# A change to a kernel

A Trainium2 kernel in raw Bass. Each change is traced through the code before it is run; then its result is given, and at the end why.

## The inputs

From the reference program:

~~~python
kernel_name = 'mk_vit_tower_cls_d2_tok_img1024_r4_02f7ba'
~~~

The reference program's inputs, by name, type and shape:

~~~text
x: float32 [64, 64, 64, 3]
cls_tok: float32 [1, 1, 256]
L0_tok_W: float32 [768, 256]
L0_attn_W_qkv: float32 [768, 256]
L0_attn_b_qkv: float32 [768]
L0_attn_W_out: float32 [256, 256]
L0_attn_b_out: float32 [256]
L0_ffn_in_proj_w: float32 [768, 256]
L0_ffn_in_proj_b: float32 [768]
L0_ffn_out_proj_w: float32 [256, 256]
L0_ffn_out_proj_b: float32 [256]
L0_ffn_gate_w: float32 [8, 256]
L0_ffn_gate_b: float32 [8]
L0_ffn_expert_w: float32 [8, 256, 256]
L0_ffn_expert_b: float32 [8, 256]
L0_ffn_ln1_w: float32 [256]
L0_ffn_ln1_b: float32 [256]
L0_ffn_ln2_w: float32 [256]
L0_ffn_ln2_b: float32 [256]
L1_attn_w_gate: float32 [256, 4]
L1_attn_w_q: float32 [256, 128]
L1_attn_w_k: float32 [4, 256, 128]
L1_attn_w_v: float32 [4, 256, 256]
L1_attn_w_gk1: float32 [4, 256, 16]
L1_attn_w_gk2: float32 [4, 16, 128]
L1_attn_b_gk: float32 [4, 128]
L1_attn_w_ks: float32 [256, 128]
L1_attn_w_vs: float32 [256, 256]
L1_attn_w_gk1s: float32 [256, 16]
L1_attn_w_gk2s: float32 [16, 128]
L1_attn_b_gks: float32 [128]
L1_attn_w_g: float32 [256, 256]
L1_attn_w_o: float32 [256, 256]
L1_attn_norm_w: float32 [64]
L1_ffn_Wr: float32 [256, 8]
L1_ffn_Wg: float32 [8, 256, 512]
L1_ffn_Wu: float32 [8, 256, 512]
L1_ffn_Wd: float32 [8, 512, 256]
L1_ffn_Sg: float32 [256, 512]
L1_ffn_Su: float32 [256, 512]
L1_ffn_Sd: float32 [512, 256]
~~~

## The kernel

This version passes the check below. Parts that the changes do not touch are left out, as marked.

~~~python
from contextlib import ExitStack
import concourse.bass as bass
from concourse import mybir
F32 = mybir.dt.float32
BF16 = mybir.dt.bfloat16
U32 = mybir.dt.uint32
ALU = mybir.AluOpType
ACT = mybir.ActivationFunctionType
AX = mybir.AxisListType
B, PATCHES, S = 64, 16, 17
E = 256
KC = E // 128
# ... lines 13 to 15 left out
TOK = SEQS * S
# ... lines 17 to 24 left out
PAIRM = MEM // 2
NE1, FF = 8, 512
EPS = 1e-5
# ... lines 28 to 78 left out
ARENA = {"tok": WIDTH["tok"], "patches": 2 * FC * TOK, "l0": WIDTH["l0"], "l0f": WIDTH["l0f"], "area0": AREA,
         "l1": WIDTH["l1"]}
EARLY = sum(w for k, w in ARENA.items() if k != "l1") // EW
FREED = 2
TAIL_TILES = 4
AHEAD = 4
WIDE = FF // 128 * TOK
def view(ap, off, *dims):
    return bass.AP(ap.tensor, ap.offset + off, [list(ap.ap[0])] + [list(d) for d in dims])
PLACES = {
    "pe": {
        "begin_first": (165.5, 414, 568.8, 641, 701.5),
        "front_first": (-440.7, -354.8, -310.1, -260.6, -258.5, -159, -132.9, -109, -77.5, -65.7, -61.1, -5, 20.8, 24.3, 51.7,
                        62.2, 117.2, 160.3, 204, 213.9, 231.6, 247.6, 270.2, 270.2, 309.9, 387.2),
        "back": (-258.9, -258.9, -258.9, -249.8, -233.7, -181.3, -128, -101.8, -30.8, -14.1, 15, 36, 36.6, 39, 41.4,
                 65, 108.8, 118.8, 124, 124, 142.4, 153.1, 196.7, 213.4, 239.1, 259.3),
        "begin": (339.6, 474.3, 523.5, 555.1, 747.1),
        "front": (-516.4, -308.9, -234.9, -226.4, -185, -159.9, -122.1, -20.5, 16.1, 27.5, 41.6, 79.5, 91.3, 161.1,
                  198.9, 220.4, 221.2, 234.4, 278.7, 279.9, 284.8, 311.2, 340.5, 375.7, 402.9, 440.3),
        "route": (298.7, 319.7, 392.8),
        "back_mid": (-271.6, -204, -181.9, -178.8, -176.2, -116.4, -73.1, -57.9, -47.5, 22.8, 67.4, 70.2, 70.2, 70.2, 75.1,
                     87.3, 113.9, 129.5, 150.7, 152.8, 164.9, 166.6, 215.3, 230.5, 246.8, 255.1),
        "front_last": (-584.8, -530.6, -220.5, -176.9, -138.1, -125.6, -68.2, -34.3, 56.3, 62.9, 100.5, 135.7, 135.7, 223.2,
                       234.7, 234.8, 237, 237, 242.9, 248.4, 261.7, 323, 350.3, 457.1, 516, 537.6),
        "route_mid": (286.5, 295.4, 409.9),
        "back_last": (-108.2, -108.2, -95, -88.8, -76.3, -71.9, -62, -59.3, -59.3, -49.3, -42.9, -39.5, -36.2, -33.1, -32.4,
                      -20.4, -6.3, -6.3, -6.2, -5.8, -5.2, -3.8, -1.2, 23.9, 52.5, 56),
        "route_last": (87, 117, 165.4),
# ... lines 107 to 142 stand in the diff
    "dve": {
        "begin_first": (603.9, 615, 795, 816.9),
        "front_first": (-531.3, -500.6, -461.8, -360.3, -217.4, -190.6, -150.3, -144.5, -144.5, -132.2, -102.6, -83, -27.5,
                        0.5, 22.1, 93.4, 236.5, 277.4, 320.1, 405.7, 456.4, 490.7, 638.5, 736.6, 787.2, 935.2),
        "back": (-452.2, -363.3, -300.6, -297.6, -249.6, -204, -176.9, -104.7, -6.2, 44.6, 126.7, 158, 193.8, 231.5,
                 313.7, 324.2),
        "begin": (551.7, 592.3, 707.7, 782),
        "front": (-487.4, -423.5, -387, -300, -250.7, -232.3, -196.9, -144.5, -92.8, 26.4, 56.1, 91.4, 119.4, 128.5,
                  183.9, 226.6, 274.7, 305, 425.2, 427, 438.6, 541.3, 577.4, 637.7, 679.4, 799.5),
        "route": (504.6, 527.9, 619),
        "back_mid": (-454.2, -439.3, -413.8, -339.5, -235.5, -130.4, -109.7, -97.9, -91.9, -52.8, -37.5, 31.5, 223.5,
                     334.9, 440.1, 497.4),
        "front_last": (-536.5, -485.1, -463.8, -422.2, -355.2, -289.1, -217.1, -127.5, -79.8, -44, 11.7, 20.2, 69.6, 71.3,
                       76.1, 100.6, 290.6, 320.1, 338.5, 534.1, 732.1, 750.8, 820.8, 858.3, 1063.2, 1141.2),
        "route_mid": (619.4, 653.6, 843.8),
        "back_last": (-124, -108.5, -106.4, -106.4, -79.6, -44.6, -39.7, -4.1, -2.6, 24, 25.7, 25.7, 38.7, 59.9, 113.4,
                      170.2),
        "route_last": (170.3, 170.3, 252.3),
        "shared": (-71.4, -58.6, -35, -20, 23, 25.8, 29.6, 87.4, 105.6, 131.5, 170.2, 357.2),
    },
}
class Steps:
    def __init__(self, eng, sem):
        self.eng, self.sem, self.n = eng, sem, 0
    def mark(self, ins):
        ins.then_inc(self.sem, 1)
        self.n += 1
    def wait(self):
        self.eng.wait_ge(self.sem, self.n)
    def end(self):
        self.wait()
        self.eng.sem_clear(self.sem)
# ... lines 175 to 184 left out
def in_turn(*parts):
    for p in parts:
        yield from p
def placed(places, half):
    for n, _ in enumerate(half):
        yield places[n]
def all_groups(eng, name, begin, front, back, route, shared, once=lambda: None):
    at = PLACES[name]
    b = lambda u, i, key="begin": placed(at[key], begin(u, i))
    f = lambda u, i, key="front": placed(at[key], front(u, i))
    k = lambda u, i, key="back": placed(at[key], back(u, i))
    r = lambda u, i, key="route": placed(at[key], route(u, i))
    weave(b(0, 0, "begin_first"))
    once()
    weave(f(0, 0, "front_first"), b(1, 0, "begin_first"))
# ... lines 200 to 202 left out
    weave(k(0, PAIRS - 1, "back_mid"), f(1, PAIRS - 1, "front_last"), r(0, PAIRS - 1, "route_mid"))
    weave(in_turn(k(1, PAIRS - 1, "back_last"), r(1, PAIRS - 1, "route_last")), placed(at["shared"], shared()))
def tower_kernel(nc, xp_d, packs_d, masks_d, experts_d, xs_d, out_d):
    with ExitStack() as ctx, ExitStack() as phase1:
        def keep(name, shape, dt=F32):
            return ctx.enter_context(nc.sbuf_tensor(name, shape, dt))
        def sb(name, shape, dt=F32):
            return phase1.enter_context(nc.sbuf_tensor(name, shape, dt))
        def sem(name):
            return ctx.enter_context(nc.semaphore(name))
        PS = [ctx.enter_context(nc.psum_tensor(f"ps{u}", [128, 4, 512], F32)) for u in (0, 1)]
        pack = {"route": keep("pack_route", [128, WIDTH["route"]])}
        h_all = keep("h_all", [128, GROUPS, E])
        held = keep("held", [128, NE1])
        xn_row = [keep(f"xn_row{u}", [128, E + MARKS]) for u in (0, 1)]
        row_u = [keep(f"row_u{u}", [128, 2], U32) for u in (0, 1)]
        xT_all = keep("xT_all", [128, KC * GROUPS * TOK])
        arena = keep("arena", [128, SLOTS * EW])
        used = 0
        for k, w in ARENA.items():
            pack[k] = arena[:, used:used + w]
            used += w
        area = sb("area", [128, AREA])
        pack["gk"] = area[:, 0:WIDTH["gk"]]
        xp = [pack["patches"][:, u * FC * TOK:(u + 1) * FC * TOK] for u in (0, 1)]
        C = {}
        for k, parts in PACKS.items():
            at = 0
            for name, w in parts:
                C[name] = pack[k][:, at:at + w]
                at += w
# ... lines 234 to 240 stand in the diff
        xn = [t[:, 0:E] for t in xn_row]
        xa = two("xa", [128, E])
        hb = two("hb", [128, E])
        xT = two("xT", [128, 4 * TOK])
        xTs = two("xT_by_step", [128, KC * 128])
        vS = two("v_padded", [128, H0 * 32])
        rdT = two("rdenT", [128, 2 * TOK])
        cT = two("cT", [128, TOK])
        qS, kS = two("q_shared", [128, TOK]), two("k_shared", [128, TOK])
        vsh = two("v_shared", [128, E])
        gs = two("silu_g", [128, E])
        ohT = two("combineT", [128, PAIRM * TOK])
        qM = two("q_mem", [128, MEM * SLOT])
        kM = two("k_mem", [128, MEM * SLOT])
        vM = two("v_mem", [128, PAIRM * E])
# ... lines 256 to 262 stand in the diff
        ssum, rsum = two("ssum", [128, 1]), two("rsum", [128, 1])
        mxh = two("mxh", [128, H0])
        nbq = [sb(f"minus_bq{k}", [128, KC]) for k in (0, 1)]
        c0, c1, cw = two("c0", [128, 8]), two("c1", [128, 8]), two("cw", [128, 8])
        mxp = two("mxp", [128, 8])
        p12, rp = two("p12", [128, 1]), two("rp", [128, 1])
        rt, w2, t9, s1, vd, code = (two(n, [128, 4]) for n in ("rt", "w2", "t9", "s1", "vd", "code"))
        ms, mse, rs4 = (two(n, [128, 4]) for n in ("ms", "mse", "rs4"))
        chose, both, place = two("chose", [128, 2 * NE1]), two("both", [128, NE1]), two("place", [128, NE1])
        pc, psum, rps = two("pc", [128, 2]), two("psum", [128, 1]), two("rps", [128, 1])
        row_f = two("row_f", [128, 2])
        U = [pack["area0"], area]
        SC = H0 * TOK
        dA = [U[u][:, 0:SC] for u in (0, 1)]
        kPT = [U[u][:, SC:2 * SC] for u in (0, 1)]
        qT = [U[u][:, 2 * SC:2 * SC + 2 * TOK] for u in (0, 1)]
        pT = [U[u][:, SC:2 * SC] for u in (0, 1)]
        rr = [U[u][:, SC:SC + E] for u in (0, 1)]
        rq = [U[u][:, SC + E:SC + 2 * E] for u in (0, 1)]
        acc = [U[u][:, 0:E] for u in (0, 1)]
        xg = [U[u][:, 0:512] for u in (0, 1)]
        OH = [U[u][:, 1024:1280] for u in (0, 1)]
        OHw = [U[u][:, 1280:1536] for u in (0, 1)]
        az = [U[u][:, 1536:1536 + DECAYS] for u in (0, 1)]
        qMh = [U[u][:, QM_AT:QS_AT] for u in (0, 1)]
        qSh = [U[u][:, QS_AT:EG_AT] for u in (0, 1)]
        egs = [U[u][:, EG_AT:AREA] for u in (0, 1)]
# ... lines 290 to 306 left out
        pool_ready = sem("pool_ready")
        own_f = {e: sem(f"{e}_front_step") for e in ("dve", "act")}
        own_b = {e: sem(f"{e}_back_step") for e in ("dve", "act")}
        stats, rstd_ready, norm = (
            {"a": sem(f"{n}_begin"), "f": sem(f"{n}_front"), "b": sem(f"{n}_back")} for n in (
                "stats", "rstd_ready", "norm"))
# ... lines 313 to 334 left out
        def nth(i, k, per_half, u):
            return i * (2 * per_half) + (u * per_half + k + 1)
# ... lines 337 to 339 left out
        ROOTS = 4
# ... lines 341 to 344 left out
        def _(sp):
# ... lines 346 to 354 left out
            sp.wait_ge(pool_ready, 3)
# ... lines 356 to 367 left out
            sp.wait_ge(stats["a"], nth(PAIRS - 1, 0, 1, 1))
# ... lines 369 to 379 left out
        def _(pe):
            mm, tp = nc.tensor.matmul, nc.tensor.transpose
            pe.wait_ge(landed["start"], 32)
            def turn(u, tk, half, blocks, bank=3):
                for c, s in enumerate(blocks):
                    last = tp(PS[u][:, bank, c * TOK:c * TOK + tk], s, C["turner"][:tk, :tk])
                last.then_inc(turned[half], 1)
# ... lines 387 to 408 left out
            def begin(u, i):
# ... lines 410 to 428 left out
            def front(u, i):
                tk = tokens(u, i)
                for k in (0, 1):
# ... lines 432 to 471 left out
                    for c in range(KC):
                        yield
                        pe.wait_ge((pt_act, pt_dve)[c], nth(i, k, 2, u))
                        for half in (0, 1):
                            for q in range(4):
                                hd = 8 * c + 2 * q + half
                                last = mm(PS[u][32 * q:32 * q + 32, 1, c * TOK:c * TOK + tk], C["ones_by_half"][:tk, half * 32:(half + 1) * 32],
                                          pT[u][:tk, hd * TOK:hd * TOK + tk], start=(half == 0), stop=(half == 1))
                        if c == KC - 1:
                            last.then_inc(rden, 1)
                        for half in (0, 1):
                            for q in range(4):
                                hd = 8 * c + 2 * q + half
                                last = mm(PS[u][32 * q:32 * q + 32, 0, c * TOK:c * TOK + tk], vS[u][:tk, hd * 32:(hd + 1) * 32],
                                          pT[u][:tk, hd * TOK:hd * TOK + tk], start=(half == 0), stop=(half == 1))
# ... lines 487 to 513 left out
            def back(u, i):
# ... lines 515 to 699 left out
                                  arena[:, 2 * KC * FF + f * E:2 * KC * FF + (f + 1) * E], start=(f == 0), stop=(f == FF // 128 - 1))
                    last.then_inc(sh_downed, 1)
                yield
                gated(0)
                yield
                upped(0)
                for n in range(1, TAIL_TILES):
                    yield
                    gated(n)
                    yield
                    downed(n - 1)
                    yield
                    upped(n)
                yield
                downed(TAIL_TILES - 1)
            def once():
                pe.wait_ge(landed["small"], 32)
                for n in range(GATES * KC):
                    j, c = divmod(n, KC)
                    last = mm(PS[1][:, n // 4, n % 4 * 128:(n % 4 + 1) * 128], C["wgk1T"][:LOW, j * E + c * 128:j * E + (c + 1) * 128],
                              C["wgk2"][:LOW, j * 128:(j + 1) * 128], start=True, stop=True)
                last.then_inc(fused, 1)
            all_groups(pe, "pe", begin, front, back, route, shared, once)
        @block.scalar
        def _(act):
            A = nc.scalar.activation
            nc.scalar.preload_act_table_set("natural_log_exp_and_others")
            act.wait_ge(landed["l0"], 16)
# ... lines 728 to 739 stand in the diff
                for n in (0, 1):
                    last = A(qT[u][:, n * TOK:n * TOK + tk], PS[u][:, 0, n * TOK:n * TOK + tk],
# ... lines 742 to 747 stand in the diff
            def front(u, i):
                tk = tokens(u, i)
                own = Steps(act, own_f["act"])
                for k in (0, 1):
                    if k == 1:
                        yield
                        copy_turn(u, "f", nth(i, 0, TF, u)).then_inc(turn_copied["f"], 1)
                        yield
                        act.wait_ge(x_kept[u], i + 1)
                        copy_turn(u, "f", nth(i, 1, TF, u), bank=0, to=2).then_inc(turn_copied["f"], 1)
                        yield from copy_q(u, tk, i, 1)
                    for b in range(4):
                        yield
                        act.wait_ge(maxed, nth(i, 4 * k + b, 8, u))
                        for hd in range(4 * b, 4 * b + 4):
                            last = A(dA[u][:tk, hd * TOK:hd * TOK + tk], PS[u][:tk, hd // 4, (hd % 4) * TOK:(hd % 4) * TOK + tk],
                                     ACT.Exp, scale=-1.0, bias=mxh[u][:tk, hd:hd + 1])
                        last.then_inc(exped, 1)
                    yield
                    act.wait_ge(p_turned, nth(i, 2 * k, 4, u))
                    turned_heads = [512, 2], [TOK, 4], [1, tk]
                    A(view(pT[u][:tk], 0, [4 * TOK, 2], [TOK, 4], [1, tk]), view(PS[u][:tk, 0, :], 0, *turned_heads), ACT.Copy).then_inc(pt_act, 1)
                    yield
                    act.wait_ge(rden, nth(i, k, 2, u))
                    rd = view(rdT[u][:], 0, [TOK, KC], [1, tk])
# ... lines 773 to 778 stand in the diff
                softmax_exp(u, tk, "f", nth(i, 0, 1, u), NE0, pr)
# ... lines 780 to 785 stand in the diff
                seqs = tk // S
                own = Steps(act, own_b["act"])
                def sigmoid_parts(g, dst):
                    own.mark(A(dst, g, ACT.Abs))
                    own.wait()
                    own.mark(A(dst, dst, ACT.Exp, scale=-1.0))
                    own.wait()
                    A(dst, dst, ACT.Ln, bias=1.0).then_inc(sig_out, 1)
                    yield
                    act.wait_ge(sig_in, nth(i, 0, 1, u))
                    A(dst, dst, ACT.Exp).then_inc(sig_out, 1)
                yield
                copy_turn(u, "b", nth(i, 0, TB, u)).then_inc(turn_copied["b"], 1)
                A(view(xTs[u][:], 0, [128, KC], [SEQS, S], [1, seqs]), view(PS[u][:, 3, :], 0, [TOK, KC], [1, S], [S, seqs]),
                  ACT.Copy).then_inc(by_step, 1)
                yield
                softmax_exp(u, tk, "b", nth(i, 0, 2, u), MEM, pr)
                yield
                act.wait_ge(gate["b"], nth(i, 0, 2, u))
                A(gs[u][:tk, :], PS[u][:tk, 1, 0:E], ACT.Copy).then_inc(g_copied, 1)
                yield
                act.wait_ge(sh_prod, nth(i, 0, 1, u))
                A(qS[u][:], PS[u][:, 2, 0:TOK], ACT.Copy, scale=QSCALE1)
                A(kS[u][:], PS[u][:, 2, TOK:2 * TOK], ACT.Copy).then_inc(sh_copied, 1)
                yield
                act.wait_ge(vs_prod, nth(i, 0, 1, u))
                A(vsh[u][:TOK, :], PS[u][:TOK, 3, 0:E], ACT.Copy).then_inc(sh_copied, 1)
                yield
                act.wait_ge(g_copied, nth(i, 0, 1, u))
                yield from sigmoid_parts(gs[u][:tk, :], egs[u][:tk, :])
# ... lines 816 to 823 left out
                A(qM[u][:], PS[u][:, 1, 0:256], ACT.Copy, scale=QSCALE1)
# ... lines 825 to 829 left out
                own.mark(A(az[u], az[u], ACT.Exp, scale=-1.0))
                own.wait()
                A(az[u], az[u], ACT.Ln, bias=1.0).then_inc(lned, 1)
                yield
                act.wait_ge(vm_prod, nth(i, 0, 1, u))
                A(vM[u][:], PS[u][:, 2, :], ACT.Copy).then_inc(qm_copied, 1)
                def mem_exp(mp):
                    act.wait_ge(exponents, nth(i, mp, PAIRM, u))
                    for side in (0, 1):
                        m = 2 * mp + side
                        last = A(U[u][:, m * MCOLS:(m + 1) * MCOLS], PS[u][:, side, 0:MCOLS], ACT.Exp, scale=1.0 / GATE_NORM)
                    last.then_inc(dexped_m, 1)
                def sh_exp(b, bank):
                    lo, hi = S_BANKS[b]
                    act.wait_ge(sh_exponents, nth(i, b, SB, u))
                    A(U[u][:, lo:hi], PS[u][:, bank, 0:hi - lo], ACT.Exp, scale=1.0 / GATE_NORM).then_inc(dexped, 1)
                yield
                mem_exp(0)
                yield
                sh_exp(0, 2)
                yield
                sh_exp(1, 3)
                yield
                mem_exp(1)
                yield
                sh_exp(2, 2)
                yield
                act.wait_ge(om_prod, nth(i, 0, 1, u))
# ... lines 858 to 863 stand in the diff
                yield
                copy_turn(u, "b", nth(i, 2, TB, u), bank=1, to=2).then_inc(turn_copied["b"], 1)
                yield
                softmax_exp(u, tk, "b", nth(i, 1, 2, u), NE1, pr)
            def shared():
                for n in range(TAIL_TILES):
                    e, g = sh_e[n % 2], PS[0][:, 3 * (n % 2), 0:WIDE]
                    yield
                    act.wait_ge(sh_gated, n + 1)
                    A(e, g, ACT.Abs).then_inc(sh_act, 1)
                    act.wait_ge(sh_act, 2 * n + 1)
                    A(e, e, ACT.Exp, scale=-1.0).then_inc(sh_act, 1)
                    act.wait_ge(sh_act, 2 * n + 2)
                    A(e, e, ACT.Ln, bias=1.0).then_inc(sh_logged, 1)
                    yield
                    act.wait_ge(sh_low, n + 1)
                    A(e, e, ACT.Exp).then_inc(sh_sig, 1)
            def once():
                act.wait_ge(fused, 1)
                for b in range(2):
                    A(wgk[:, b * 512:(b + 1) * 512], PS[1][:, b, :], ACT.Copy)
                A(wgk[:, 1024:GATES * KC * 128], PS[1][:, 2, 0:GATES * KC * 128 - 1024], ACT.Copy).then_inc(fuse_copied, 1)
            all_groups(act, "act", begin, front, back, route, shared, once)
        @block.gpsimd
        def _(pool):
            G = nc.gpsimd
            for u in UU:
                G.memset(vS[u][:], 0.0)
                G.memset(lg4[u][:], FAR)
# ... lines 893 to 898 stand in the diff
            G.memset(held[:], -1.0).then_inc(pool_ready, 1)
            pool.wait_ge(landed["start"], 32)
            for n, t in enumerate((blank, *xn_row)):
                G.tensor_copy(t[:, E:], C["row_marks"][:, n * MARKS:(n + 1) * MARKS]).then_inc(pool_ready, 1)
            for u in UU:
                pool.sem_inc(xn_free[u], 1)
# ... lines 905 to 916 stand in the diff
                    yield
                    pool.wait_ge(landed["l0"], 16)
                    if k == 0:
                        pool.wait_ge(norm["a"], nth(i, 0, 1, u))
# ... lines 921 to 932 stand in the diff
                pool.wait_ge(onehot, nth(i, 0, 1, u))
                G.tensor_tensor(view(OHw[u][:tk], 0, [SLOT, MEM], [1, SLOT]), view(OH[u][:tk], 0, [SLOT, MEM], [1, SLOT]),
                                view(w2[u][:tk], 0, [1, MEM], [0, SLOT]), ALU.mult).then_inc(weighted, 1)
                yield
                pool.wait_ge(landed["late"], 32)
                pool.wait_ge(sh_copied, nth(i, 0, 2, u))
                G.tensor_tensor(view(qSh[u], 0, [H1, TOK], [1, H1]), view(qS[u][:], 0, [1, TOK], [0, H1]),
                                view(C["hsel"], 0, [0, TOK], [1, H1]), ALU.mult).then_inc(q_spread, 1)
                yield
                pool.wait_ge(qm_copied, nth(i, 0, 2, u))
                G.tensor_tensor(view(qMh[u], 0, [SLOTS_USED * H1, MEM], [H1, SLOTS_USED], [1, H1]), view(qM[u][:], 0, [SLOT, MEM], [1, SLOTS_USED], [0, H1]),
                                view(C["hsel"], 0, [0, MEM], [0, SLOTS_USED], [1, H1]), ALU.mult).then_inc(q_spread, 1)
                for p, steps in enumerate(S_PARTS):
                    at, wide = S_AT[p]
                    yield
                    pool.wait_ge(dexped, nth(i, max(p - 1, 0), SB, u))
                    e = view(U[u][:], at, [wide, len(steps)], [1, wide])
                    G.tensor_tensor(e, e, view(kS[u][:], 0, [0, len(steps)], [1, wide]), ALU.mult).then_inc(sh_pairs, 1)
                yield
                pool.wait_ge(landed["late"], 32)
                pool.wait_ge(gs_ready, nth(i, 0, 1, u))
                G.tensor_tensor(gs[u][:tk, :], gs[u][:tk, :], C["norm_w"][:tk, :], ALU.mult).then_inc(gs_scaled, 1)
# ... lines 955 to 962 stand in the diff
                pool.wait_ge(turn_copied["b"], nth(i, 2, TB, u))
                G.tensor_copy(view(xT_all[:], (2 * i + u) * TOK, [GROUPS * TOK, KC], [1, TOK]),
                              view(xT[u][:], 2 * TOK, [TOK, KC], [1, TOK])).then_inc(x_kept[u], 1)
                if (u, i) == (1, PAIRS - 1):
                    return
                pool.wait_ge(cleared, (NE1 + 1) * 16)
                pool.wait_ge(placed_rows[u], i + 2)
                for j in (0, 1):
                    G.indirect_dma_start(xs_d, bass.IndirectOffsetOnAxis(row_u[u][:tk, j:j + 1], 0),
                                         xn_row[u][:tk, :], None).then_inc(scattered[u], 16)
            all_groups(pool, "pool", begin, front, back, route, lambda: ())
        @block.vector
        def _(dve):
            V = nc.vector
            TT, TS, STT = V.tensor_tensor, V.tensor_scalar, V.scalar_tensor_tensor
            dve.wait_ge(pool_ready, 5)
            dve.wait_ge(landed["start"], 32)
            def statistics(own, u, tk, half, src):
# ... lines 981 to 993 stand in the diff
                return STT(dst[u][:tk, :], src[u][:tk, :], rstd[u][:tk, :], C[b][:tk, :], ALU.mult, ALU.add)
            def two_largest(own, u, tk, half, n, x):
                own.wait()
                own.mark(V.max(mx8[u][:tk, :], x[u][:tk, :]))
                own.wait()
                TS(d8[u][:tk, 0:n], x[u][:tk, 0:n], mx8[u][:tk, 0:1], None, ALU.subtract).then_inc(logits[half], 1)
                own.mark(V.max_index(ix[u][:tk, :], mx8[u][:tk, :], x[u][:tk, :]))
                own.wait()
                own.mark(V.tensor_copy(ixf[u][:tk, :], ix[u][:tk, 0:2]))
                own.wait()
            def inverse_sum(own, u, tk, half, value):
                dve.wait_ge(softmaxed[half], value)
                own.mark(V.reciprocal(rsum[u][:tk, :], ssum[u][:tk, :]))
            def split_keys(u, tk, i, k):
                yield
                dve.wait_ge(landed["l0"], 16)
                dve.wait_ge(qkv[k], nth(i, k, 3, u))
                for c in range(KC):
                    last = STT(view(kPT[u], 2 * c * TOK, [TOK, 2], [1, tk]), view(PS[u][:, 1, :], c * TOK, [0, 2], [1, tk]),
                               C[f"bqk{k}"][:, 2 + c:3 + c], view(C["headmask"], 0, [1, 2], [0, tk]), ALU.add, ALU.mult)
                last.then_inc(k_split[k], 1)
            def copy_v(u, tk, i, k):
                yield
                dve.wait_ge(qkv[k], nth(i, 2 - 2 * k, 3, u))
                pairs = [2 * D0, 8], [D0, 2], [1, D0]
                TT(view(vS[u][:tk], 0, [64, 8], [48, 2], [1, D0]), view(PS[u][:tk, 2, :], 0, *pairs),
                   view(C[f"bv{k}"][:tk], 0, *pairs), ALU.add).then_inc(v_copied[k], 1)
            def begin(u, i):
                own = Steps(dve, own_b["dve"])
                yield
                dve.wait_ge(tok_used[u], i + 1)
                own.mark(TT(h[u][:TOK, :], PS[u][:TOK, 2, 0:E], C["cls_rows"][:TOK, :], ALU.add))
                statistics(own, u, TOK, "a", h)
                yield
                dve.wait_ge(rstd_ready["a"], nth(i, 0, 1, u))
                normalize(u, TOK, "a", h, xa)
                own.end()
                yield from split_keys(u, TOK, i, 0)
                yield from copy_v(u, TOK, i, 0)
            def front(u, i):
                tk = tokens(u, i)
                own = Steps(dve, own_f["dve"])
                mark, wait = own.mark, own.wait
                for k in (0, 1):
                    if k == 1:
                        yield from copy_v(u, tk, i, 1)
                        yield from split_keys(u, tk, i, 1)
                    for b in range(4):
                        yield
                        dve.wait_ge(scores, nth(i, 4 * k + b, 8, u))
                        V.tensor_reduce(mxh[u][:tk, 4 * b:4 * b + 4], view(PS[u][:tk, b, :], 0, [TOK, 4], [1, tk]), AX.X, ALU.min).then_inc(maxed, 1)
                    yield
                    dve.wait_ge(p_turned, nth(i, 2 * k + 1, 4, u))
                    V.tensor_copy(view(pT[u][:tk], 8 * TOK, [4 * TOK, 2], [TOK, 4], [1, tk]),
# ... lines 1048 to 1059 left out
                    mark(TT(dst[u][:tk, :], PS[u][:tk, 1, 0:E], hb[u][:tk, :], ALU.add))
                    statistics(own, u, tk, "f", dst)
                    if k == 0:
                        yield
                        dve.wait_ge(rstd_ready["f"], nth(i, 0, ROOTS, u))
# ... lines 1065 to 1071 left out
                        TT(view(rr[u][:tk], 1, [2, 128]), view(rq[u][:tk], 1, [2, 128]), view(rr[u][:tk], 1, [2, 128]), ALU.add).then_inc(roped, 1)
                    else:
                        yield
                        dve.wait_ge(landed["late"], 32)
                        weighted_norm(own, u, tk, nth(i, 1, ROOTS, u), xn, xa, "ln1_w", "ln1_b").then_inc(norm["f"], 1)
                yield
                dve.wait_ge(gate["f"], nth(i, 0, 1, u))
                mark(TT(lg[u][:tk, :], PS[u][:tk, 0, 0:NE0], C["b_gate0"][:tk, :], ALU.add))
                two_largest(own, u, tk, "f", NE0, lg)
                mark(TS(c0[u][:tk, :], C["eight"][:tk, :], ixf[u][:tk, 0:1], None, ALU.is_equal))
                wait()
                mark(STT(c1[u][:tk, :], C["eight"][:tk, :], ixf[u][:tk, 1:2], c0[u][:tk, :], ALU.is_equal, ALU.add))
# ... lines 1084 to 1087 left out
                for j in range(4):
                    yield
                    for e in range(2):
# ... lines 1091 to 1098 left out
                        ins = STT(acc[u][:tk, :], PS[u][:tk, 1 + j % 3, e * E:(e + 1) * E], cw[u][:tk, 2 * j + e:2 * j + e + 1],
                                  (xa if (j, e) == (0, 0) else acc)[u][:tk, :], ALU.mult, ALU.add)
# ... lines 1101 to 1107 left out
                mark(TT(acc[u][:tk, :], acc[u][:tk, :], PS[u][:tk, 0, 256:512], ALU.add))
                statistics(own, u, tk, "f", acc)
                yield
                mark(weighted_norm(own, u, tk, nth(i, 2, ROOTS, u), acc, xa, "ln2_w", "ln2_b"))
                wait()
                mark(TT(h[u][:tk, :], h[u][:tk, :], xa[u][:tk, :], ALU.add))
                statistics(own, u, tk, "f", h)
                own.end()
            def back(u, i):
                tk = tokens(u, i)
                own = Steps(dve, own_b["dve"])
# ... lines 1119 to 1126 left out
                dve.wait_ge(rstd_ready["f"], nth(i, 3, ROOTS, u))
# ... lines 1128 to 1130 left out
                mark(V.tensor_copy(lg4[u][:tk, 0:MEM], PS[u][:tk, 1, E:E + MEM]))
                two_largest(own, u, tk, "b", MEM, lg4)
                mark(TS(t9[u][:tk, :], C["eight"][:tk, 0:MEM], ixf[u][:tk, 0:1], None, ALU.is_equal))
                wait()
                STT(rt[u][:tk, :], C["eight"][:tk, 0:MEM], ixf[u][:tk, 1:2], t9[u][:tk, :], ALU.is_equal, ALU.add).then_inc(routed, 1)
# ... lines 1136 to 1141 left out
                mark(V.tensor_reduce(p12[u][:tk, :], c0[u][:tk, 0:MEM], AX.X, ALU.add))
                wait()
                mark(V.reciprocal(rp[u][:tk, :], p12[u][:tk, :]))
                wait()
                mark(TS(w2[u][:tk, :], c0[u][:tk, 0:MEM], rp[u][:tk, :], None, ALU.mult))
# ... lines 1147 to 1149 left out
                mark(TS(t9[u][:tk, :], PS[u][:tk, 0, 12:16], -float(SLOTS_USED), 0.0, ALU.add, ALU.max))
# ... lines 1151 to 1155 left out
                mark(STT(code[u][:tk, :], s1[u][:tk, :], C["seq9"][:tk, :], vd[u][:tk, :], ALU.add, ALU.mult))
# ... lines 1157 to 1159 left out
                yield from sigmoid(gs[u][:tk, :], egs[u][:tk, :])
# ... lines 1161 to 1163 left out
                TT(lgz[u][:], PS[u][:, 3, 0:DECAYS], C["bgk"], ALU.add).then_inc(z_ready, 1)
# ... lines 1165 to 1197 left out
                mark(V.tensor_copy(oS[u][:tk, :], PS[u][:tk, 2, 0:E]))
# ... lines 1199 to 1201 left out
                mark(V.tensor_reduce(ms[u][:tk, :], view(sq[u][:tk], 0, [DV, H1], [1, DV]), AX.X, ALU.add))
                wait()
                TS(mse[u][:tk, :], ms[u][:tk, :], 1.0 / DV, EPS, ALU.mult, ALU.add).then_inc(rms_ms, 1)
# ... lines 1205 to 1213 left out
                TT(view(h_all[:tk], (2 * i + u) * E, [1, E]), h[u][:tk, :], PS[u][:tk, 1, 0:E], ALU.add)
                mark(TT(h[u][:tk, :], h[u][:tk, :], PS[u][:tk, 1, 0:E], ALU.add))
                statistics(own, u, tk, "b", h)
                yield
                dve.wait_ge(rstd_ready["b"], nth(i, 0, 1, u))
                normalize(u, tk, "b", h, xn)
                own.end()
            def route(u, i):
                tk = tokens(u, i)
                own = Steps(dve, own_r)
# ... lines 1224 to 1226 left out
                mark(V.tensor_copy(lg[u][:tk, :], PS[u][:tk, 0, 0:NE1]))
# ... lines 1228 to 1232 left out
                TT(both[u][:tk, :], chose[u][:tk, 0:NE1], chose[u][:tk, NE1:2 * NE1], ALU.add).then_inc(chosen, 1)
                V.tensor_copy(xn_row[u][:tk, FIRST:FIRST + 1], ixf[u][:tk, 0:1])
                yield
                inverse_sum(own, u, tk, "b", nth(i, 1, 2, u))
                mark(V.max(mxp[u][:tk, :], pr[u][:tk, :]))
                wait()
                mark(TS(pc[u][:tk, :], mxp[u][:tk, 0:2], rsum[u][:tk, :], None, ALU.mult))
# ... lines 1240 to 1242 left out
                TS(xn_row[u][:, ROW:ROW + 1], xn_row[u][:, ROW:ROW + 1], float(2 * TOK), None, ALU.add)
                mark(STT(psum[u][:tk, :], pc[u][:tk, 0:1], 1e-20, pc[u][:tk, 1:2], ALU.add, ALU.add))
                mark(TT(place[u][:tk, :], held[:tk, :], PS[u][:tk, 0, 16:16 + NE1], ALU.add))
                wait()
                mark(V.reciprocal(rps[u][:tk, :], psum[u][:tk, :]))
                mark(TT(held[:], held[:], PS[u][:, 0, 24:24 + NE1], ALU.add))
# ... lines 1249 to 1252 left out
                mark(V.tensor_reduce(row_f[u][:tk, :], chose2, AX.X, ALU.add))
                wait()
                mark(STT(row_f[u][:tk, :], ixf[u][:tk, :], float(REGION), row_f[u][:tk, :], ALU.mult, ALU.add))
                wait()
                V.tensor_copy(row_u[u][:tk, :], row_f[u][:tk, :]).then_inc(placed_rows[u], 1)
                own.end()
            def shared():
                for n in range(TAIL_TILES):
# ... lines 1261 to 1272 left out
                    TT(h_all[:TOK, n, :], h_all[:TOK, n, :], PS[0][:TOK, 2, 0:E], ALU.add).then_inc(sh_added, 1)
            all_groups(dve, "dve", begin, front, back, route, shared)
# ... lines 1275 to 1277 left out
def expert_phase(nc, ctx, PS, C, arena, w_landed, h_all, xT_all, held, xn_last, row_last, placed_last, shared_added, scattered, out_stored, experts_d, xs_d, out_d):
    def sb(name, shape, dt=F32):
        return ctx.enter_context(nc.sbuf_tensor(name, shape, dt))
    def sem(name):
        return ctx.enter_context(nc.semaphore(name))
    over, nt, tend, moved = sb("over", [128, NE1 * FULL]), *(sb(n, [128, NE1]) for n in ("nt", "tend", "moved"))
    tno, first = sb("tile_expert", [128, TILES]), sb("is_first", [128, TILES])
    weight, row_no = sb("row_weight", [128, TILES]), sb("row_no", [128, TILES], U32)
    past, tef, teu = sb("past", [128, TILES * NE1]), sb("tef", [128, TILES]), sb("teu", [128, TILES], mybir.dt.int32)
    steps_, trf, tru = sb("row_steps", [128, TILES * NE1]), sb("tile_row_f", [128, TILES]), sb("tile_row_u", [128, TILES], mybir.dt.int32)
    xs = [sb(f"xs{n}", [128, E + MARKS]) for n in range(AHEAD)]
    xsT, eg, hm, hmT, y = ([sb(f"{n}{u}", [128, w]) for u in (0, 1)]
# ... lines 1290 to 1414 left out
    def _(act):
        A = nc.scalar.activation
# ... lines 1417 to 1420 left out
        def log_part(t):
            e = inner_of(t, eg[t % 2][:])
            act.wait_ge(astep, 2 * t + 1)
            A(e, e, ACT.Exp, scale=-1.0).then_inc(astep, 1)
            act.wait_ge(astep, 2 * t + 2)
            A(e, e, ACT.Ln, bias=1.0).then_inc(logged, 1)
        def sigmoid(t):
            e = inner_of(t, eg[t % 2][:])
            act.wait_ge(lowered, t + 1)
            A(e, e, ACT.Exp).then_inc(sigmoided, 1)
# ... lines 1431 to 1433 left out
        def copy_y(t):
# ... lines 1435 to 1438 left out
            if routed(t):
                act.wait_ge(row_marked, j + 1)
                A(y[t % 2][:], PS[t % 2][:, 0, 256:512], ACT.Copy, scale=weight[:, j:j + 1]).then_inc(y_copied, 1)
# ... lines 1442 to 1459 left out
    def _(pool):
        G = nc.gpsimd
        pool.wait_ge(placed_last, PAIRS + 1)
        for j in (0, 1):
            G.indirect_dma_start(xs_d, bass.IndirectOffsetOnAxis(row_last[:LAST_TOK, j:j + 1], 0), xn_last[:LAST_TOK, :],
                                 None).then_inc(scattered[1], 16)
        pool.wait_ge(out_stored, GROUPS * 16)
        for t in range(ALL):
# ... lines 1468 to 1471 left out
            if is_shared(t):
                first, n = tokens_of(j)
                G.dma_start(out_d[first:first + n, :], y[t % 2][:n, :], accum_op=ALU.add).then_inc(y_stored[t % 2], 16)
            else:
                G.indirect_dma_start(out_d, bass.IndirectOffsetOnAxis(row_no[:, j:j + 1], 0), y[t % 2][:], None,
                                     bounds_check=B * S - 1, oob_is_err=False, compute_op=ALU.add).then_inc(y_stored[t % 2], 16)
    @block.vector
    def _(dve):
        V = nc.vector
        TT, TS, STT = V.tensor_tensor, V.tensor_scalar, V.scalar_tensor_tensor
# ... lines 1482 to 1490 left out
        link(V.tensor_reduce(nt[T, :], view(over[T], 0, [FULL, NE1], [1, FULL]), AX.X, ALU.add))
        link(V.tensor_tensor_scan(tend[T, :], C["step_e"][T, :], nt[T, :], 0.0, ALU.mult, ALU.add))
        link(TS(moved[T, :], nt[T, :], -128.0, float(REGION), ALU.mult, ALU.add))
        link(TT(view(past[T], 0, [NE1, TILES], [1, NE1]), view(C["tile_no"][T], 0, [1, TILES], [0, NE1]),
                view(tend[T], 0, [0, TILES], [1, NE1]), ALU.is_ge))
        link(V.tensor_reduce(tef[T, :], view(past[T], 0, [NE1, TILES], [1, NE1]), AX.X, ALU.add))
        link(TT(view(steps_[T], 0, [NE1, TILES], [1, NE1 - 1]), view(past[T], 0, [NE1, TILES], [1, NE1 - 1]),
                view(moved[T], 0, [0, TILES], [1, NE1 - 1]), ALU.mult))
        link(V.tensor_reduce(trf[T, :], view(steps_[T], 0, [NE1, TILES], [1, NE1 - 1]), AX.X, ALU.add))
        link(TT(trf[T, :], trf[T, :], C["tile_row"][T, :], ALU.add))
        link(TS(trf[T, :], trf[T, :], float(NE1 * REGION), None, ALU.min))
        link(V.tensor_copy(tru[T, :], trf[T, :]))
        link(TS(tno[T, :], tef[T, :], float(NE1 - 1), None, ALU.min))
        link(TS(tef[T, :], tno[T, :], 1.0, float(EW), ALU.add, ALU.mult))
        V.tensor_copy(teu[T, :], tef[T, :]).then_inc(tables, 1)
        def copy_rows(t):
# ... lines 1507 to 1509 left out
            V.tensor_copy(xsT[u][:], PS[u][:, 0, 0:256]).then_inc(r_copied, 1)
            at = slice(j, j + 1)
            V.tensor_copy(row_no[:, at], x[:, ROW:ROW + 1])
            link(STT(first[:, at], x[:, FIRST:FIRST + 1], tno[:, at], x[:, DW:DW + 1], ALU.is_equal, ALU.mult))
            TT(weight[:, at], first[:, at], x[:, W1:W1 + 1], ALU.add).then_inc(row_marked, 1)
# ... lines 1515 to 1536 left out
def _pack_arrays(inp, np):
# ... lines 1538 to 1559 left out
    half = np.arange(64) // 32
    a["ones_by_half"] = row((np.arange(64) % 32 // D0 == half).astype(f))
# ... lines 1562 to 1583 left out
    bias = np.zeros((128, PAIRM + 1, 128), f)
    bias[:, :PAIRM] = inp["L1_attn_b_gk"].reshape(PAIRM, 2, 1, 128).repeat(SLOT, 2).transpose(1, 2, 0, 3).reshape(128, PAIRM, 128)
    bias[SLOT - 1::SLOT, :PAIRM] = FAR
    bias[:TOK, PAIRM], bias[TOK, PAIRM] = inp["L1_attn_b_gks"], FAR
    a["bgk"] = bias.reshape(128, -1)
# ... lines 1589 to 1635 left out
def kernel(**inputs):
# ... lines 1637 to 1639 left out
    from concourse.bass_utils import run_bass_kernel_spmd as run
# ... lines 1641 to 1671 left out
~~~

## The check

Each version is built for the chip and then run in the instruction-level simulator with its race detector on. The run must end, and the outputs must be finite and agree with the reference within bounds. A version can fail by a data race, a semaphore race, a deadlock, NaN or inf, wrong values, a read of memory that it has not written, or a refusal by the build. The simulator fills memory that was never written with NaN and refuses most reads of bytes that still belong to an earlier tile.

## Change 1, to the kernel above

~~~diff
--- before.py
+++ after.py
@@ -107,36 +107,36 @@
         "shared": (-121.4, -121.4, -121.4, -54.4, -37.3, -8.1, 9.9, 43.2, 47.9, 54.9, 66.8, 166.7),
     },
     "act": {
-        "begin_first": (111.9, 191.1),
-        "front_first": (-465.8, -443.4, -443.4, -326.3, -287.8, -233.6, -221.3, -184.1, -120.8, -103.8, -90.6, -89.6, -78.6,
-                        -74.5, -74.5, -73.8, -72.9, 9.8),
+        "begin_first": (111.8, 111.9, 191.1),
+        "front_first": (-465.8, -443.4, -443.4, -326.3, -287.8, -233.6, -221.4, -221.3, -184.1, -120.8, -103.8, -90.6, -89.6,
+                        -78.6, -74.5, -74.5, -73.9, -73.8, -72.9, 9.8, 196.1, 221.1),
         "back": (-217.1, -210.2, -204.5, -166, -154.9, -154.9, -72.9, -1.5, 28.5, 29.4, 58.3, 58.3, 58.5, 60.5, 89.9,
-                 89.9, 102.8, 120.9, 131.6),
-        "begin": (224.3, 402.6),
-        "front": (-494.3, -214.1, -195.6, -191.8, -175.1, -98.9, 37, 66, 92.8, 105, 105, 111, 115.9, 124.8, 130.9, 137,
-                  160.3, 179.6),
+                 89.9, 102.8, 120.9, 131.6, 141.6),
+        "begin": (224.2, 224.3, 402.6),
+        "front": (-494.3, -214.1, -195.6, -191.8, -175.1, -98.9, 36.9, 37, 66, 92.8, 105, 105, 111, 115.9, 124.8, 130.9,
+                  136.9, 137, 160.3, 179.6, 407.6, 432.6),
         "route": (165.2, 171.6),
         "back_mid": (-377.8, -339.4, -296.4, -252.7, -243.7, -202.4, -193.8, -172.7, -148.9, -148.9, -133.4, -111.3,
-                     -104.8, -89.1, -89.1, -89.1, -89.1, -80.2, 23.1),
-        "front_last": (-494.7, -394, -306.4, -287.6, -258.8, -242, -145.8, -130.5, -87.8, -86.9, -80.4, -46.4, -20.9, -6.6,
-                       -3.6, 7.6, 85.7, 221.8),
+                     -104.8, -89.1, -89.1, -89.1, -89.1, -80.2, 23.1, 33.1),
+        "front_last": (-494.7, -394, -306.4, -287.6, -258.8, -242, -145.9, -145.8, -130.5, -87.8, -86.9, -80.4, -46.4, -20.9,
+                       -6.6, -3.6, 7.5, 7.6, 85.7, 221.8, 231.8, 281.8),
         "route_mid": (39.1, 93.9),
         "back_last": (-165.5, -127.9, -124.1, -105.3, -98, -90.9, -90.9, -77, -74.5, -33.3, -28.6, -13.7, -7.5, -7.5, -7.5,
-                      -7.5, 9.5, 10.3, 19.5),
+                      -7.5, 9.5, 10.3, 19.5, 22.5),
         "route_last": (79.1, 89),
         "shared": (-141.8, -72.2, -70.3, -20.1, 10.1, 16.7, 50.8, 73.5),
     },
     "pool": {
-        "begin_first": (33.5,),
-        "front_first": (-350.7, -256.4, -240.5, -22.7, 75.2, 390.9),
-        "back": (-513, -470.7, -288.3, -264.1, -240.7, -228.2, -207.5, -180.9, -152.8, 29.1),
-        "begin": (-92,),
-        "front": (-423.4, -365.6, -217, -8.4, 83, 197),
+        "begin_first": (),
+        "front_first": (-350.7, -240.5),
+        "back": (-513, -470.7, -288.3, -264.1, -240.7, -228.2, -207.5, -180.9, -152.8),
+        "begin": (),
+        "front": (-423.4, -217),
         "route": (69.9,),
-        "back_mid": (-432, -394.1, -380.7, -252.4, -237.4, -232.9, -227.9, -197.3, -108.2, -7.9),
-        "front_last": (-553.5, -419.8, -182.9, -62.1, 109.7, 204.9),
+        "back_mid": (-432, -394.1, -380.7, -252.4, -237.4, -232.9, -227.9, -197.3, -108.2),
+        "front_last": (-553.5, -182.9),
         "route_mid": (34.9,),
-        "back_last": (-88.9, 4.5, 4.5, 30.5, 48.7, 67.9, 69.6, 69.6, 75.5, 99.5),
+        "back_last": (-88.9, 4.5, 4.5, 30.5, 48.7, 67.9, 69.6, 69.6, 75.5),
         "route_last": (127.2,),
         "shared": (),
     },
@@ -234,7 +234,7 @@
         masks = sb("masks", [128, 3 * TOK], BF16)
         blank = sb("blank_row", [128, E + MARKS])
         wgk = sb("gate_weights", [128, GATES * KC * 128])
-        roots = sb("roots", [128, 4])
+        roots, eps = sb("roots", [128, 4]), sb("eps", [128, 1])
         def two(name, shape, dt=F32):
             return [sb(f"{name}{u}", shape, dt) for u in (0, 1)]
         h = two("h", [128, E])
@@ -256,7 +256,7 @@
         lgz = two("log_decay", [128, DECAYS])
         AbM = two("a_mem", [128, PAIRM * H1 * 128])
         AbS = two("a_shared", [128, H1 * TOK])
-        st, mv, ve, rstd = two("st", [128, 6]), two("mv", [128, 2]), two("ve", [128, 1]), two("rstd", [128, 1])
+        st, mv, lv, rstd = two("st", [128, 6]), two("mv", [128, 2]), two("log_var", [128, 1]), two("rstd", [128, 1])
         lg, lg4, d8, pr, mx8 = (two(n, [128, 8]) for n in ("lg", "lg4", "d8", "pr", "mx8"))
         ix = two("ix", [128, 8], U32)
         ixf = two("ixf", [128, 2])
@@ -728,12 +728,18 @@
             for k in (0, 1):
                 A(nbq[k][:], C[f"bqk{k}"][:, 0:KC], ACT.Copy, scale=-float(D0) ** -0.5).then_inc(bias_scaled, 1)
             act.wait_ge(bias_scaled, 2)
+            act.wait_ge(pool_ready, 3)
             def copy_turn(u, half, value, bank=3, to=0):
                 act.wait_ge(turned[half], value)
                 return A(xT[u][:, to * TOK:(to + 2) * TOK], PS[u][:, bank, 0:2 * TOK], ACT.Copy)
             def softmax_exp(u, tk, half, value, n, dst):
                 act.wait_ge(logits[half], value)
                 A(dst[u][:tk, 0:n], d8[u][:tk, 0:n], ACT.Exp, accum_out=ssum[u][:tk, :]).then_inc(softmaxed[half], 1)
+            def inverse_root(own, u, tk, half, value):
+                act.wait_ge(stats[half], value)
+                own.mark(A(lv[u][:tk, :], mv[u][:tk, 1:2], ACT.Ln, bias=eps[:tk, :]))
+                own.wait()
+                A(rstd[u][:tk, :], lv[u][:tk, :], ACT.Exp, scale=-0.5).then_inc(rstd_ready[half], 1)
             def copy_q(u, tk, i, k):
                 yield
                 act.wait_ge(qkv[k], nth(i, k + 1, 3, u))
@@ -742,6 +748,10 @@
                              ACT.Identity, bias=nbq[k][:, n:n + 1], scale=-float(D0) ** -0.5)
                 last.then_inc(q_copied[k], 1)
             def begin(u, i):
+                own = Steps(act, own_b["act"])
+                yield
+                inverse_root(own, u, TOK, "a", nth(i, 0, 1, u))
+                own.end()
                 yield
                 copy_turn(u, "a", nth(i, 0, 1, u)).then_inc(turn_copied["a"], 1)
                 yield from copy_q(u, TOK, i, 0)
@@ -773,6 +783,8 @@
                     own.mark(A(rd, view(PS[u][:, 1, :], 0, [TOK, KC], [1, tk]), ACT.Ln))
                     own.wait()
                     A(rd, rd, ACT.Exp, scale=-1.0).then_inc(rden_copied, 1)
+                    yield
+                    inverse_root(own, u, tk, "f", nth(i, k, ROOTS, u))
                 yield
                 copy_turn(u, "f", nth(i, 2, TF, u)).then_inc(turn_copied["f"], 1)
                 yield
@@ -780,6 +792,9 @@
                 yield
                 act.wait_ge(c_turned, nth(i, 0, 1, u))
                 A(cT[u][:NE0, :], PS[u][:NE0, 0, 128:128 + TOK], ACT.Copy).then_inc(c_copied, 1)
+                for n in (2, 3):
+                    yield
+                    inverse_root(own, u, tk, "f", nth(i, n, ROOTS, u))
                 own.end()
             def back(u, i):
                 tk = tokens(u, i)
@@ -858,6 +873,8 @@
                 A(oM[u][:], PS[u][:, 1, :], ACT.Copy).then_inc(om_copied, 1)
                 yield
                 copy_turn(u, "b", nth(i, 1, TB, u)).then_inc(turn_copied["b"], 1)
+                yield
+                inverse_root(own, u, tk, "b", nth(i, 0, 1, u))
                 own.end()
             def route(u, i):
                 tk = tokens(u, i)
@@ -893,6 +910,7 @@
                 G.memset(AbM[u][:], 0.0)
                 G.memset(AbS[u][:], 0.0)
             G.memset(roots[:], -0.5)
+            G.memset(eps[:], EPS)
             for u in UU:
                 G.memset(xTs[u][:], 0.0)
             G.memset(blank[:, 0:E], 0.0).then_inc(pool_ready, 1)
@@ -905,12 +923,8 @@
                 pool.sem_inc(placed_rows[u], 1)
                 pool.sem_inc(x_kept[u], 1)
             pool.wait_ge(pool_ready, 5)
-            def inverse_root(u, tk, half, value):
-                pool.wait_ge(stats[half], value)
-                G.tensor_tensor(rstd[u][:tk, :], ve[u][:tk, :], roots[:tk, 0:1], ALU.pow).then_inc(rstd_ready[half], 1)
             def begin(u, i):
-                yield
-                inverse_root(u, TOK, "a", nth(i, 0, 1, u))
+                yield from ()
             def front(u, i):
                 tk = tokens(u, i)
                 for k in (0, 1):
@@ -921,12 +935,6 @@
                     else:
                         pool.wait_ge(norm["f"], nth(i, 0, LNF, u))
                     G.tensor_tensor(hb[u][:tk, :], (h, xa)[k][u][:tk, :], C[f"bo{k}"][:tk, :], ALU.add).then_inc(res_ready, 1)
-                    yield
-                    inverse_root(u, tk, "f", nth(i, k, ROOTS, u))
-                yield
-                inverse_root(u, tk, "f", nth(i, 2, ROOTS, u))
-                yield
-                inverse_root(u, tk, "f", nth(i, 3, ROOTS, u))
             def back(u, i):
                 tk = tokens(u, i)
                 yield
@@ -955,8 +963,6 @@
                 yield
                 pool.wait_ge(rms_ms, nth(i, 0, 1, u))
                 G.tensor_tensor(rs4[u][:tk, :], mse[u][:tk, :], roots[:tk, 0:4], ALU.pow).then_inc(rms_ready, 1)
-                yield
-                inverse_root(u, tk, "b", nth(i, 0, 1, u))
             def route(u, i):
                 tk = tokens(u, i)
                 yield
@@ -981,13 +987,11 @@
                 own.wait()
                 own.mark(V.bn_stats(st[u][:tk, :], src[u][:tk, :]))
                 own.wait()
-                own.mark(V.bn_aggr(mv[u][:tk, :], st[u][:tk, :]))
-                own.wait()
-                TS(ve[u][:tk, :], mv[u][:tk, 1:2], EPS, None, ALU.add).then_inc(stats[half], 1)
+                V.bn_aggr(mv[u][:tk, :], st[u][:tk, :]).then_inc(stats[half], 1)
             def normalize(u, tk, half, src, dst):
                 TS(dst[u][:tk, :], src[u][:tk, :], mv[u][:tk, 0:1], rstd[u][:tk, :], ALU.subtract, ALU.mult).then_inc(norm[half], 1)
             def weighted_norm(own, u, tk, value, src, dst, w, b):
-                own.wait()
+                dve.wait_ge(stats["f"], value)
                 own.mark(STT(src[u][:tk, :], src[u][:tk, :], mv[u][:tk, 0:1], C[w][:tk, :], ALU.subtract, ALU.mult))
                 own.wait()
                 dve.wait_ge(rstd_ready["f"], value)
~~~

### Trace

1. Hunks in order.
 - PLACES: "act" begin keys 2 to 3 entries, front keys 18 to 22, back keys 19 to 20. "pool" begin keys 1 to 0, front keys 6 to 2, back keys 10 to 9.
 - New SBUF `eps` [128,1]. `ve` becomes `lv` ("log_var").
 - ACT: wait `pool_ready` 3, new `inverse_root` (Ln, then Exp) on `mv`, `lv`, `rstd`, semaphores `stats`, `rstd_ready` and `own`. Calls in `begin` (with a new `Steps` on `own_b["act"]`), in `front` (roots 0 to 3) and in `back`.
 - Pool: memset of `eps`; all uses of its `inverse_root` removed; `begin` yields nothing.
 - DVE: `bn_aggr` now increments `stats`; `weighted_norm` waits `stats["f"]` instead of `own`.

2. Does each piece have a place? `placed` takes `places[n]` per yield.
 - ACT `begin` yields root, copy_turn, copy_q: 3, and `(111.8, 111.9, 191.1)` has 3.
 - ACT `front`: k=0 gives 4 + 1 + 1 + root = 7. k=1 gives 3 + 4 + 1 + 1 + root = 10. Three more pieces and two roots make 22.
 - `front_first` has 13 + 9 = 22, `front` 16 + 6, `front_last` 14 + 8.
 - ACT `back` lists have 15 + 5, 12 + 8 and 15 + 5 = 20.
 - Pool `front` yields twice with 2 places; `back` loses one piece and one place.
 The counts agree.

3. Who writes `eps` before the first Ln? `G.memset(eps[:], EPS)` precedes `G.memset(blank[:, 0:E], 0.0).then_inc(pool_ready, 1)`. Increments run blank 1, held 2, row_marks copies 3 to 5. ACT waits for 3. The Trainium skill says a Pool instruction completes when all eight cores are done, and each core works its share in sequence, so blank's completion covers the earlier memset on each core. Pool reaches 3 after `landed["start"]`, which needs nothing from ACT. Closed.

4. Operands: `mv[u][:tk, 1:2]` and `lv[u]` are fp32 [P,1] in SBUF, and the bias is a [P,1] pointer, which an ACTIVATE takes. Result: exp(-0.5·ln(var+EPS)) = (var+EPS)^-0.5, the value `pow` with -0.5 gave. Ln and Exp share the preloaded `natural_log_exp_and_others` per the Trainium skill page on activation LUTs; Exp errors there are at most hundreds of ULP, about 2e-5. LayerNorm needs no more. `roots` is still written and still read for `rs4`.

5. Is Ln to Exp through `lv` ordered on ACT? `own.mark(A(lv...Ln...))`, `own.wait()`, then Exp. In `front` the earlier mark on `rd` has been waited for, so n counts 1, 2, 3, 4 and so on with no shortfall. Ordered.

6. Can `own_b["act"]` serve `begin` and `back` at once? `own.end()` clears it, and a live `back` would lose its count. Steady places: `back` ends at 141.6 and `begin` starts at 224.2. `back_mid` and `back_last` are woven without a `begin`, and `begin_first` stands alone or with `front_first`, which uses `own_f`. `weave` and lines 200-202 are left out; by the printed places the users are disjoint. In `begin` the clear comes before the next yield, after n=1 is waited for. DVE's `begin` shares `own_b["dve"]` with its `back` on the same pattern (324.2 before 551.7).

7. Does DVE still see its own `mv`? `normalize` reads `mv` after `rstd_ready`, and that increment follows ACT's read of a completed `bn_aggr`. `weighted_norm` reads `mv` before rstd, but now waits `stats["f"]` at its value. For i=0, u=0, k=1 that is nth(0,1,4,0)=2, the second statistics of the half; ln2 uses index 2, value 3. With u=1, i=1, index 1 the value is 8+4+2=14, again its own second. The dropped `own.wait` guarded marks, but `statistics` waits on `bn_stats`, and no mark stands between it and `weighted_norm`. Closed by the wait on `stats`.

8. Write after read on `mv`, `lv`, `rstd`: between any two statistics of one u, DVE waits `rstd_ready` (f0, f1, f2, f3 in `back`, b, a). That increment follows Ln and Exp, so `bn_aggr` cannot overtake ACT's read, nor the next Ln the Exp. DVE issues its rstd reader before the next `bn_aggr`, with `own.wait` steps between. No overlap.

9. Removed Pool waits: does a Pool access now run early? `hb` writes wait `norm["a"]` or `norm["f"]`; `OHw` waits `onehot`; `qSh` waits `sh_copied`; `gs` waits `gs_ready`; `rs4` waits `rms_ms`; the `xT_all` copy waits `turn_copied["b"]`. Each names its producer. In the other direction, Pool's results carry `res_ready`, `weighted`, `q_spread`, `sh_pairs`, `gs_scaled`, `rms_ready` and `x_kept`. Some of the consumers' waits are in omitted lines.

10. Deadlock on ACT's in-order queue. Roots 0 and 1 sit 0.1 before a `copy_turn` of the same half (-221.4/-221.3, 36.9/37, 7.5/7.6) that needs the normalised row anyway. `begin`'s root is likewise at 224.2/224.3. Their own waits hold back nothing new on ACT's queue.

11. Roots 2 and 3 in `front_first`: 196.1 and 221.1, after ACT's begin pieces 111.8, 111.9, 191.1. DVE must pass 603.9 and 615 (its wait for rstd a) before its final front pieces 787.2 and 935.2; ACT has already issued that root. `split_keys` at 795 needs turn_copied a, issued at 111.9. Steady: 407.6 and 432.6 follow copy_q at 402.6. Last: 231.8 and 281.8 follow cT at 221.8 and route_mid at 93.9. ACT owes `front` nothing else by then.

12. Root b: steady place 141.6, ahead of the front softmax at 160.3. DVE must reach its stats piece, 313.7, the one before normalise at 324.2. Its front pieces up to 305 include the ln1 norm, needing root 1 at 136.9, issued earlier. The gate piece, counted from the end as index 18, is at 425.2 and follows. No cycle.

13. Root b in `back_last`, 22.5, ahead of ACT's shared pieces 50.8 and 73.5 (n=3). DVE's stats piece is at 113.4; shared pieces before it end at 105.6, index 8, which closes n=2, with ACT's n=2 parts at 10.1 and 16.7. DVE's n=3 starts at 131.5. PE: downed(2) at 54.9 and back at 56 precede upped(3) at 66.8. This was the tightest place, and it clears.

14. Weighing: the riskiest new access is DVE's in-place STT reading `mv`, closed by `dve.wait_ge(stats["f"], value)`; next is root b's position in `back_last`, closed by 113.4 < 131.5. The `eps` tile adds one column, so growth is small. Residual doubt lies in omitted lines. The forecast is a pass.

Verdict before the run: it passes the check (chance of passing: 88 in 100).

### Result

The version passed the check.

## Why change 1 passed

A near version deadlocked:

~~~text
DeadlockException: Deadlock detected!
simulate(): machine quiescent with 15 timeline(s) still parked — deadlock:
  Core 0: DVE waits for ACT, ACT waits for DVE.
  Core 0: DVE is stuck at I-6033 (TensorScalarPtr, kernel.py:992): rstd_ready_begin (Sem140) is 1 and must be >= 2. ACT I-4044 (Activation, kernel.py:742) would add 1, but comes 6 instructions after I-4032, where ACT is stuck; 8 more instructions would add to it.
  Core 0: ACT is stuck at I-4032 (Activation, kernel.py:740): stats_front (Sem138) is 2 and must be >= 3. DVE I-6052 (BNStatsA
~~~

From that version to this one:

~~~diff
--- before.py
+++ after.py
@@ -110,10 +110,10 @@
         "begin_first": (111.8, 111.9, 191.1),
         "front_first": (-465.8, -443.4, -443.4, -326.3, -287.8, -233.6, -221.4, -221.3, -184.1, -120.8, -103.8, -90.6, -89.6,
-                        -78.6, -74.5, -74.5, -73.9, -73.8, -72.9, 9.8, 19.8, 69.8),
+                        -78.6, -74.5, -74.5, -73.9, -73.8, -72.9, 9.8, 196.1, 221.1),
         "back": (-217.1, -210.2, -204.5, -166, -154.9, -154.9, -72.9, -1.5, 28.5, 29.4, 58.3, 58.3, 58.5, 60.5, 89.9,
                  89.9, 102.8, 120.9, 131.6, 141.6),
         "begin": (224.2, 224.3, 402.6),
         "front": (-494.3, -214.1, -195.6, -191.8, -175.1, -98.9, 36.9, 37, 66, 92.8, 105, 105, 111, 115.9, 124.8, 130.9,
-                  136.9, 137, 160.3, 179.6, 189.6, 239.6),
+                  136.9, 137, 160.3, 179.6, 407.6, 432.6),
         "route": (165.2, 171.6),
         "back_mid": (-377.8, -339.4, -296.4, -252.7, -243.7, -202.4, -193.8, -172.7, -148.9, -148.9, -133.4, -111.3,
~~~

ACT runs its queue in order, so each new `inverse_root` can block everything placed after it. The case that the near run exposes is root 2 of the first front half. It waits for `stats["f"]` at nth(0, 2, 4, 0) = 3, which DVE supplies from its late front pieces, at 787.2 by the places. Before that, DVE must pass its begin piece at 615. There `normalize` waits for `rstd_ready["a"]` at nth(0, 0, 1, 1) = 2, from the begin root that ACT places at 111.8. The entries `196.1, 221.1` in `front_first` put roots 2 and 3 behind 111.8, 111.9 and 191.1, so that increment is issued first.

The near version had `19.8, 69.8`. ACT reached root 2 before the begin root of the other half. Its message shows both sides: ACT I-4032 stuck with `stats_front` 2 of 3, DVE I-6033 stuck with `rstd_ready_begin` 1 of 2, and ACT I-4044, which would add 1, six instructions behind. The steady list had the same shape: 189.6 stood before 224.2, where 407.6 now follows 402.6. That part was not reached by the message. The deciding rule is in-order issue on ACT, read from the code's placement and confirmed by the message.

On a chip. No chip run of this version is shown, and a pass in the simulator leaves that open.

The trace in hindsight. Step 11 decided it: it puts roots 2 and 3 after ACT's begin pieces and has DVE pass 615 before 787.2 and 935.2, exactly the cycle of the near run. The piece counts of step 2 (22 and 20) and the values 2 and 14 of step 7 recount correctly. Step 6 leans on the left-out `weave`, as does every comparison of places. Step 12's "counted from the end as index 18" and step 13's "which closes n=2" lean on left-out DVE lines. Step 4's "LayerNorm needs no more" was a guess about the bounds. The pass settles, for the simulator, the accuracy doubt and the doubts of cycles at the back roots and of the shared step semaphore.

To carry over. When a waiting operation moves to another in-order engine of a hand-interleaved kernel, compare its place with the pieces of the other half that its producer must get past first. Do this for the first, steady and last orderings separately.
